# Two-layer decoder with cross-attention, routed experts and a ternary gated feed-forward

A Trainium2 kernel in raw Bass, and a series of changes to it. Each change is traced through the code, then its result is given.

The kernel runs three blocks in turn: `layer0_attention`, `experts` and `layer1`, each with one instruction stream per engine and explicit semaphores. The first block loads `X`, `CTX` and the weights, transposes the weights through PSUM, runs cross-attention over 16 batch entries in a software pipeline, and scatters each row to two expert regions of `slots_in`. The `experts` block walks `SLOT_TILES` tiles of 128 rows through load, transpose, two matmul steps and a store to `slots_out`, while it quantises and transposes the second layer's weights in the same bodies. `layer1` gathers the rows back, adds them to `X`, runs a second attention and the quantised gated feed-forward, and stores `out`. In the `experts` block, `run` issues the bodies, `stage` says which pipeline steps a body holds, and counts of tiles on semaphores order the engines.

## The inputs

The reference program's inputs, by name, type and shape:

~~~text
x: float32 [16, 128, 512]
ctx_512: float32 [16, 128, 128]
L0_xattn_Wq: float32 [512, 512]
L0_xattn_Wkv_expand: float32 [1024, 128]
L0_xattn_Wout: float32 [512, 512]
L0_ffn_Wg: float32 [8, 512]
L0_ffn_W1: float32 [8, 256, 512]
L0_ffn_W2: float32 [8, 512, 256]
L0_ffn_W3: float32 [8, 256, 512]
L0_ffn_bias: float32 [8]
L1_ffn_gate_w: float32 [2816, 512]
L1_ffn_down_w: float32 [512, 1408]
L1_ffn_gate_norm_w: float32 [512]
L1_ffn_down_norm_w: float32 [1408]
~~~

## The kernel

This version passes the check below. Parts that the changes do not touch are left out, as marked.

~~~python
from contextlib import ExitStack
import concourse.bass as bass
from concourse import mybir
P = 128
ALU = mybir.AluOpType
ACT = mybir.ActivationFunctionType
AX = mybir.AxisListType
F32 = mybir.dt.float32
BF16 = mybir.dt.bfloat16
I32 = mybir.dt.int32
U32 = mybir.dt.uint32
B = 16
H = 512
HC = H // P
L = 128
EPS = 1e-5
NH0, HD0 = 16, 32
E, FF = 8, 256
FC = FF // P
QH, KVH, HD1 = 32, 8, 16
GROUP = QH // KVH
INTER = 1408
IC = INTER // P
GATE_TILES = 2 * INTER // P
SLOT_TILES = (2 * B * P + E * (P - 1)) // P + 1
SLOT_TILES += SLOT_TILES % 2
SLOTS = SLOT_TILES * P
REGION = B * P + P
ZERO_ROW = E * REGION
NEG = -3.0e38
BIG = 3.0e38
ROUND = 12582912.0
GATE_ABS = GATE_TILES * H // B
DOWN_ABS = HC * INTER // B
CHUNKS = [(0, 512), (512, 512), (1024, 384)]
HG = 4
def need(eng, sem, value, alone=False):
    if isinstance(value, int) and value <= 0:
        return
    eng.wait_ge(sem, value)
    if alone and not isinstance(value, int):
        eng.nop(nofuse=True)
def at(t, i, *rest):
    if isinstance(i, int):
        return t[(slice(None), i) + rest]
    ap = t[(slice(None), bass.ds(i, 1)) + rest]
    n = len(ap.shape)
    names = " ".join("abcdef"[k] for k in range(n - 2))
    return ap.rearrange(f"p o {names} -> p (o a) {names[2:]}" if n > 2 else "p o -> p o")
def bodies(eng, count, body, head=1, tail=1):
    for b in range(2 * head):
        body(b, b % 2, b // 2)
    with eng.Fori(head, count // 2 - tail) as j:
        for p in range(2):
            body(j * 2 + p, p, j)
    for b in range(count - 2 * tail, count):
        body(b, b % 2, b // 2)
class Steps:
    def __init__(self, eng, sem, per=0, alone=False):
        self.eng, self.sem, self.per, self.alone, self.first, self.base, self.n = eng, sem, per, alone, 0, 0, 0
    def loop(self, per):
        self.first, self.per, self.alone = self.n, per, True
    def body(self, b):
        self.base, self.n = b * self.per + self.first, 0
# ... lines 65 to 68 left out
    def then(self, ins):
        need(self.eng, self.sem, self.mark(ins), self.alone)
    def end(self):
        rest = self.per - self.n
        assert rest >= 0, (self.n, self.per)
        if rest:
            self.eng.drain().then_inc(self.sem, rest)
        self.n = self.per
        self.eng.wait_ge(self.sem, self.base + self.n)
def decoder_kernel(nc, x, ctx, Wq, Wkv, Wout, Wg, W1, W2, W3, bias, gate_w, down_w, gnorm, dnorm, out):
    slots_in = nc.dram_tensor("slots_in", [ZERO_ROW + P, H], F32, kind="Internal").ap()
    slots_out = nc.dram_tensor("slots_out", [SLOTS, H], F32, kind="Internal").ap()
    with ExitStack() as stack:
        def sb(name, shape, dt=F32):
            return stack.enter_context(nc.sbuf_tensor(name, shape, dt))
        def sem(name):
            return stack.enter_context(nc.semaphore(name))
        m = {}
        m["X"] = sb("X", [P, B, H])
        m["CTX"] = sb("CTX", [P, B, L])
        m["ident"] = sb("ident", [P, P])
        m["identb"] = sb("identb", [P, P], BF16)
# ... lines 91 to 99 left out
        with ExitStack() as moe:
            m["first"] = []
            m["sem"] = lambda name: m["first"].append(moe.enter_context(nc.semaphore(name))) or m["first"][-1]
            m["W13T"] = moe.enter_context(nc.sbuf_tensor("W13T", [P, E, HC, 2 * FF], F32))
            m["W2T"] = moe.enter_context(nc.sbuf_tensor("W2T", [P, E, FC, H], F32))
            for name, shape, dt in (
# ... lines 106 to 109 left out
                    ("tri", [P, P], BF16), ("onesb", [P, P], BF16),
                    ("iota", [P, SLOT_TILES], F32), ("ebase", [P, E], F32)):
                m[name] = moe.enter_context(nc.sbuf_tensor(name, shape, dt))
            layer0_attention(nc, m, x, ctx, Wq, Wkv, Wout, Wg, W1, W2, W3, bias, gate_w, down_w, slots_in)
            m["sem"] = sem
            experts(nc, m, gate_w, down_w, slots_in, slots_out)
        layer1(nc, m, slots_out, gnorm, dnorm, out)
def layer0_attention(nc, m, x, ctx, Wq, Wkv, Wout, Wg, W1, W2, W3, bias, gate_w, down_w, slots_in):
    X, CTX, ident, identb = m["X"], m["CTX"], m["ident"], m["identb"]
    W13T, W2T, ones, half = m["W13T"], m["W2T"], m["ones"], m["half"]
    tri, onesb, cum, iota, ebase = m["tri"], m["onesb"], m["cum"], m["iota"], m["ebase"]
    SCALE = float(HD0) ** -0.5
    NB = B + 4
    RANK = 64
    with ExitStack() as stack:
        def sb(name, shape, dt=F32):
            return stack.enter_context(nc.sbuf_tensor("a_" + name, shape, dt))
        def sem(name):
            return m["sem"]("a_" + name)
        def bank(name):
            return stack.enter_context(nc.psum_tensor("a_" + name, [P, 512], F32))
# ... lines 131 to 136 left out
        wn = sb("wn", [P, 3, H])
        pre = W13T[:, 0:2, :, :].rearrange("p e c n -> p (e c) n")
        prekv = W13T[:, 2, 0:2, :].rearrange("p c (t n) -> p (c t) n", n=P)
        preg = W13T[0:E, 3, 0, :]
        zero = W2T[:, E - 1, FC - 1, :]
# ... lines 142 to 161 left out
        V = sb("V", [P, 2, NH0, HD0 + 1])
        mx = sb("mx", [P, 2, HG])
        spare = m["R"][:, 2 * (2 * HC * H + 2 * H):][:, 0:12 * H + 4 * P].bitcast(F32)
        D = spare[:, 0:2 * H].rearrange("p (g h k) -> p g h k", g=2, h=HG)
        PT = spare[:, 2 * H:4 * H].rearrange("p (g h k) -> p g h k", g=2, h=HG)
        On = spare[:, 4 * H:5 * H]
        OT = spare[:, 5 * H:6 * H].rearrange("p (c n) -> p c n", c=HC)
        cx = spare[:, 6 * H:6 * H + P]
        ctxT = spare[:, 6 * H + P:6 * H + 2 * P]
        rden = sb("rden", [P, 2, 8])
        st = sb("st", [P, 2, 6])
        mv1 = sb("mv1", [P, 2])
        rs1 = sb("rs1", [P, 1])
        mv2 = sb("mv2", [P, 2])
        rs2 = sb("rs2", [P, 1])
        S = [bank("S0"), bank("S1")]
        T = [bank("T0"), bank("T1")]
        Fb = bank("F")
        Dk = bank("Dk")
        O = [bank("O0"), bank("O1")]
        ld_x, ld_ctx, ld_w = [sem("ld_x0"), sem("ld_x1")], sem("ld_ctx"), sem("ld_w")
        ld_stage, ld_abs = sem("ld_stage"), sem("ld_abs")
        zeroed, filled = sem("zeroed"), sem("filled")
        consts, consts_dve = sem("consts"), sem("consts_dve")
        pre_t, pre_e = sem("pre_t"), sem("pre_e")
        front = ["xT", "cT", "K", "Q", "V"]
        att = ["T0", "T1", "T2", "T3", "W0", "W1", "W2"]
        tail = ["OT", "x2T"]
        ready = {k: sem("ready_" + k) for k in front + att + tail}
        evac = {k: sem("evac_" + k) for k in front + att + tail}
        s_done, s_max, s_sub, s_exp = sem("s_done"), sem("s_max"), sem("s_sub"), sem("s_exp")
        pv_done, o_done = sem("pv_done"), sem("o_done")
        rstd1_done, rstd2_done = sem("rstd1_done"), sem("rstd2_done")
# ... lines 195 to 202 left out
        def count(kind, b):
            return b + 1 if kind in front else b if kind in att else b - 1
# ... lines 205 to 212 left out
        def before(kind, b):
            r, i = where[kind]
            ks, back = ring[r], 2 if r == "T" else 1
            while True:
                i -= back
                if i < 0:
                    i, b = i + len(ks), b - 1
                if has(ks[i], b) or (isinstance(b, int) and b < 0):
                    return ks[i], b
        def tbank(kind, p):
            return T[(p * len(ring["T"]) + where[kind][1]) % 2]
        pre_jobs = [("q", r) for r in range(HC)] + [("kv", r) for r in range(2)] + [("o", r) for r in range(HC)] \
            + [("g", 0)]
        block = stack.enter_context(nc.Block())
        @block.sync
        def _(sp):
            sp.dma_start(X[:, 0:2, :], x[0:2].rearrange("b p d -> p b d")).then_inc(ld_x[0], 16)
            sp.dma_start(CTX[:], ctx.rearrange("b p d -> p b d")).then_inc(ld_ctx, 16)
            sp.dma_start(pre[:, 0:HC, :], Wq.rearrange("(t p) n -> p t n", p=P)).then_inc(ld_w, 16)
            sp.dma_start(prekv, Wkv.rearrange("(t p) n -> p t n", p=P)).then_inc(ld_w, 16)
            sp.dma_start(pre[:, HC:2 * HC, :], Wout.rearrange("(t p) n -> p t n", p=P)).then_inc(ld_w, 16)
            sp.dma_start(preg, Wg).then_inc(ld_w, 16)
            sp.dma_start(brow[:], bias.rearrange("(a n) -> a n", a=1).broadcast_to([P, E])).then_inc(ld_w, 16)
            sp.dma_start(X[:, 2:B, :], x[2:B].rearrange("b p d -> p b d")).then_inc(ld_x[1], 16)
            def body(b, p, j):
                e, e_half = j - 1 + p, 1 - p
                if has("W0", b):
                    need(sp, ready["W2"], b - 1)
                    rows = slice(e_half * P, (e_half + 1) * P)
                    if isinstance(e, int):
                        w1, w3, w2 = W1[e], W3[e], W2[e]
                    else:
                        w1, w3, w2 = (w[bass.ds(e, 1)].rearrange("o a b -> (o a) b") for w in (W1, W3, W2))
                    sp.dma_start(wn[:, 0, :], w1[rows, :]).then_inc(ld_stage, 16)
                    sp.dma_start(wn[:, 1, :], w3[rows, :]).then_inc(ld_stage, 16)
                    sp.dma_start(wn[:, 2, :].rearrange("p (t n) -> p t n", n=P),
                                 w2[:, rows].rearrange("(t p) n -> p t n", p=P)).then_inc(ld_stage, 16)
                if has("xT", b):
                    need(sp, abs_done, b)
                    gf = gate_w.rearrange("(p a) b -> p (a b)", p=P)
                    df = down_w.rearrange("(p a) b -> p (a b)", p=P)
                    sp.dma_start(absn[:, 0:GATE_ABS], gf[:, bass.ds(b * GATE_ABS, GATE_ABS)]).then_inc(ld_abs, 16)
                    sp.dma_start(absn[:, GATE_ABS:], df[:, bass.ds(b * DOWN_ABS, DOWN_ABS)]).then_inc(ld_abs, 16)
                if isinstance(b, int) and b == 1:
                    sp.wait_ge(zeroed, 1)
                    sp.dma_start(slots_in[ZERO_ROW:ZERO_ROW + P, :], zero).then_inc(filled, 16)
            bodies(sp, NB, body, head=2, tail=3)
            sp.wait_ge(filled, 16)
        @block.gpsimd
        def _(pool):
# ... lines 263 to 276 left out
            pool.memset(cum[:], 0.0).then_inc(consts, 1)
            pool.wait_ge(consts, 8)
            pool.affine_select(out=tri[:], in_=onesb[:], compare_op=ALU.is_ge, fill=0.0, base=-1,
                               pattern=[[1, P]], channel_multiplier=-1).then_inc(consts, 1)
            pool.wait_ge(consts, 9)
            def front(b):
                need(pool, ready["cT"], b, True)
                pool.tensor_copy(cx[:], at(CTX, b)).then_inc(cx_done, 1)
                need(pool, stats1, b + 1, True)
                need(pool, xn_done, b, True)
                step.then(pool.tensor_scalar(rs1[:], mv1[:, 1:2], EPS, None, ALU.add))
                pool.tensor_tensor(rs1[:], rs1[:], half[:], ALU.pow).then_inc(rstd1_done, 1)
            pool.wait_ge(ld_ctx, 16)
            front(0)
            step.loop(4)
            def body(b, p, j):
                step.body(b)
                if routed(b, 4):
                    need(pool, rk_done, b - 3, True)
                    pool.tensor_tensor(cum[:], cum[:], both[:], ALU.add).then_inc(counted, 1)
                    need(pool, row_done, b - 3, True)
                    need(pool, sent[p], 32 * (j - 2), True)
                    step.then(pool.tensor_copy(slot[:, p, :], rowf[:]))
                    for c in range(2):
                        pool.indirect_dma_start(out=slots_in, out_offset=bass.IndirectOffsetOnAxis(
                            ap=slot[:, p, c:c + 1], axis=0), in_=xn2[:, p, :], in_offset=None).then_inc(sent[p], 16)
                    pool.tensor_copy(m["row_in"][:, :, bass.ds(b - 4, 1)].rearrange("p c o -> p (c o)"), rowf[:]
                                     ).then_inc(slot_done, 1)
                if has("xT", b + 1):
                    front(b + 1)
                if has("OT", b):
                    need(pool, stats2, b - 1, True)
                    need(pool, xn2_done, b - 2, True)
                    step.then(pool.tensor_scalar(rs2[:], mv2[:, 1:2], EPS, None, ALU.add))
                    pool.tensor_tensor(rs2[:], rs2[:], half[:], ALU.pow).then_inc(rstd2_done, 1)
                if routed(b, 3):
                    need(pool, both_done, b - 2, True)
                    pool.tensor_copy(m["pick"][:, :, bass.ds(b - 3, 1), :].rearrange("p c o e -> p c (o e)"), pk[:]
                                     ).then_inc(kept, 1)
                    pool.tensor_copy(at(m["prob"], b - 3), pr[:]).then_inc(kept, 1)
                step.end()
            bodies(pool, NB, body, head=2, tail=3)
            for q in range(2):
                pool.wait_ge(sent[q], 32 * B // 2)
        @block.tensor
        def _(pe):
            pe.wait_ge(consts, 9)
            pe.wait_ge(ld_w, 80)
            for n, (kind, r) in enumerate(pre_jobs):
                if n >= 2:
                    pe.wait_ge(pre_e, n - 1)
                bk = T[n % 2]
                if kind == "g":
                    for c in range(HC):
                        last = pe.transpose(bk[:, c * E:(c + 1) * E], preg[:, c * P:(c + 1) * P], ident[0:E, 0:E])
                else:
                    for c in range(4):
                        src = (pre[:, r, c * P:(c + 1) * P] if kind == "q" else prekv[:, 4 * r + c, :] if kind == "kv"
                               else pre[:, HC + r, c * P:(c + 1) * P])
                        last = pe.transpose(bk[:, c * P:(c + 1) * P], src, ident[:])
                last.then_inc(pre_t, 1)
            pe.wait_ge(pre_e, len(pre_jobs))
            def free(kind, b):
                k, bb = before(kind, b)
# ... lines 341 to 387 left out
            def body(b, p, j):
# ... lines 389 to 457 left out
                if a:
                    weights(b, p, j, 2)
            bodies(pe, NB, body, head=2, tail=3)
        @block.scalar
        def _(act):
            for n, (kind, r) in enumerate(pre_jobs):
                act.wait_ge(pre_t, n + 1)
                bk = T[n % 2]
                if kind == "g":
                    dst, src = WgT[:], bk[:, 0:HC * E].rearrange("p (c e) -> p c e", c=HC)
                elif kind == "kv":
                    dst, src = WkvT[:, 4 * P * r:4 * P * (r + 1)], bk[:]
                else:
# ... lines 471 to 486 left out
            def weights(b, p, j, k):
                e, half_e = j - 1 + p, 1 - p
                if k == 2 and isinstance(b, int) and b == B:
                    act.wait_ge(filled, 16)
                if k < 2:
# ... lines 492 to 495 left out
            def body(b, p, j):
                a, f, t = has("T0", b), has("xT", b), has("OT", b)
                q = 1 - p
                if a:
                    take_probs(b, p, 0)
                if f:
                    need(act, ready["Q"], b)
                    take("xT", b, xT[:], chunked(tbank("xT", p)))
                    need(act, ready["V"], b)
                    take("cT", b, ctxT[:], Fb[:, 0:P])
                if a:
                    exps(b, 2)
                    take_probs(b, p, 1)
                if f:
                    take("K", b, kT[:, p], chunked(Fb))
                if a:
                    exps(b, 3)
                if t:
                    need(act, y_done, b - 2)
                    take("OT", b, OT, chunked(tbank("OT", p)))
                if a:
                    take_probs(b, p, 2)
                if f:
                    take("Q", b, qT[:, p], chunked(Fb))
                if a:
                    take_probs(b, p, 3)
                    weights(b, p, j, 0)
                if f:
                    exps(b + 1, 0)
                    need(act, pv_done, 4 * b - 4)
                    take("V", b, V[:, p, :, 0:HD0], Fb[:].rearrange("p (h d) -> p h d", h=NH0))
                if t:
                    need(act, r_done, b - 2)
                    take("x2T", b, x2T[:], chunked(tbank("x2T", p)))
                if f:
                    exps(b + 1, 1)
                if a:
                    weights(b, p, j, 1)
                if t:
                    act.wait_ge(r_done, b - 1)
                if routed(b, 3):
                    act.wait_ge(rank_done, b - 2)
                    need(act, row_done, b - 3)
                    act.copy(rk[:], Dk[:, RANK:RANK + E]).then_inc(rk_done, 1)
                if t:
                    need(act, both_done, b - 2)
                    act.activation(ex[:], Dk[:, 0:E], ACT.Exp, scale=-1.0).then_inc(ex_done, 1)
                if a:
                    weights(b, p, j, 2)
            bodies(act, NB, body, head=2, tail=3)
        @block.vector
        def _(dve):
# ... lines 548 to 576 left out
            def front(b):
                if isinstance(b, int) and b < 2:
                    dve.wait_ge(ld_x[b], 16)
                ln_stats(at(X, b), mv1[:], 0, stats1)
            def front_norm(b):
                need(dve, rstd1_done, b + 1)
                need(dve, ready["xT"], b)
                normalise(xn[:], at(X, b), mv1, rs1, xn_done)
            front(0)
            front_norm(0)
            dve.wait_ge(consts, 9)
            step.then(dve.tensor_tensor_scan(iota[:], ones[:, 0:SLOT_TILES], ones[:, 0:SLOT_TILES], -1.0,
                                             ALU.mult, ALU.add))
            step.then(dve.tensor_scalar(ebase[:], iota[:, 0:E], float(REGION), None, ALU.mult))
            dve.tensor_scalar(order[:], iota[:, 0:E], -1.0, float(E), ALU.mult, ALU.add).then_inc(consts_dve, 1)
            dve.wait_ge(ld_w, 80)
            step.loop(19)
            def pick(c):
                step.then(dve.tensor_reduce(best[:], score[:], AX.X, ALU.max))
                step.then(dve.scalar_tensor_tensor(mark[:], score[:], best[:], order[:], ALU.is_ge, ALU.mult))
                step.then(dve.tensor_reduce(best[:], mark[:], AX.X, ALU.max))
                step.then(dve.tensor_scalar(pk[:, c, :], mark[:], best[:], None, ALU.is_equal))
            def body(b, p, j):
                a, f, t, r = has("T0", b), has("xT", b), has("OT", b), routed(b, 3)
                step.body(b)
                if a:
                    softmax_head(b, 2)
                if routed(b, 4):
# ... lines 605 to 626 left out
                if f:
                    dve.wait_ge(ld_abs, 32 * (b + 1))
                    bb = bass.ds(b, 1)
                    step.mark(dve.tensor_reduce(m["absum"][:, 0, bb], absn[:, 0:GATE_ABS], AX.X, ALU.add,
                                                apply_absolute_value=True))
# ... lines 632 to 656 left out
                step.end()
            bodies(dve, NB, body, head=2, tail=3)
def experts(nc, m, gate_w, down_w, slots_in, slots_out):
    W13T, W2T, ones = m["W13T"], m["W2T"], m["ones"]
# ... lines 661 to 664 left out
    NB = SLOT_TILES + 2
    with ExitStack() as stack:
        def sb(name, shape, dt=F32):
            return stack.enter_context(nc.sbuf_tensor("e_" + name, shape, dt))
        def sem(name):
            return m["sem"]("e_" + name)
        def bank(name, dt=F32):
            return stack.enter_context(nc.psum_tensor("e_" + name, [P, 2048 // mybir.dt.size(dt)], dt))
# ... lines 673 to 681 left out
        zeros = sb("zeros", [P, H])
        over = sb("over", [1, SLOT_TILES, E])
        te = sb("te", [1, SLOT_TILES, E])
        who = sb("who", [1, SLOT_TILES])
        first = sb("first", [1, SLOT_TILES])
        start = sb("start", [1, SLOT_TILES], I32)
        which = sb("which", [1, SLOT_TILES], I32)
        asum = sb("asum", [P, 2])
        xg = sb("xg", [P, 2, H])
# ... lines 691 to 698 left out
        XB = [bank("X0"), bank("X1")]
        GB = bank("G")
        HB = [bank("H0"), bank("H1")]
        YB = [bank("Y0"), bank("Y1")]
        WB = bank("W", BF16)
        s_sum, s_cnt, s_rows, s_table, padded, steps = (
            sem(k) for k in ("sum", "cnt", "rows", "table", "padded", "steps"))
        ld_xg = [sem("ld_xg0"), sem("ld_xg1")]
        ld_wst = [sem("ld_wst0"), sem("ld_wst1")]
        x_t, x_e, h_done, silu_done, g_done, g_t, g_e, y_done, y_e = (
            sem(k) for k in ("x_t", "x_e", "h_done", "silu_done", "g_done", "g_t", "g_e", "y_done", "y_e"))
        stored = [sem("stored0"), sem("stored1")]
        wq_r, wq_m, wq_done, wq_t, wq_e = (sem(k) for k in ("wq_r", "wq_m", "wq_done", "wq_t", "wq_e"))
        def run(eng, body):
            jobs = GATE_TILES + IC
            assert GATE_TILES % 2 == 0 and jobs < SLOT_TILES
            for b in range(4):
                body(b, b % 2, b // 2, "gate")
            with eng.Fori(2, GATE_TILES // 2) as j:
                for p in range(2):
                    body(j * 2 + p, p, j, "gate")
            with eng.Fori(GATE_TILES // 2, jobs // 2) as j:
                for p in range(2):
                    body(j * 2 + p, p, j, "down")
            j = jobs // 2
            if jobs % 2:
                body(2 * j, 0, j, "down")
                body(2 * j + 1, 1, j, None)
                j += 1
            with eng.Fori(j, NB // 2 - 1) as j:
                for p in range(2):
                    body(j * 2 + p, p, j, None)
            for p in range(2):
                body(NB - 2 + p, p, NB // 2 - 1, None)
        def stage(b, k):
            return not isinstance(b, int) or 0 <= b - k < SLOT_TILES
        block = stack.enter_context(nc.Block())
        @block.sync
        def _(sp):
            for s in m["first"]:
                sp.sem_clear(s)
            def body(b, p, j, job):
                if job:
                    need(sp, wq_r, b - 1)
                    if job == "gate":
                        sp.dma_start(wst[:, p, :], gate_w[bass.ds(b * P, P), :]).then_inc(ld_wst[p], 16)
                    else:
                        sp.dma_start(wst[:, p, :].rearrange("p (t n) -> p t n", n=P),
                                     down_w[:, bass.ds((b - GATE_TILES) * P, P)].rearrange("(t p) n -> p t n", p=P)
                                     ).then_inc(ld_wst[p], 16)
                if stage(b, 0):
                    if isinstance(b, int) and b == 0:
                        sp.wait_ge(s_table, 2)
                        sp.wait_ge(padded, 16 * E)
                    need(sp, x_t, b - 1)
                    sp.nop(nofuse=True)
                    row = sp.value_load(start[0:1, bass.ds(b, 1)], min_val=0, max_val=ZERO_ROW)
                    sp.dma_start(xg[:, p, :], slots_in[bass.ds(row, P), :]).then_inc(ld_xg[p], 16)
                if stage(b, 3):
                    sp.wait_ge(y_e, b - 2)
                    sp.dma_start(slots_out[bass.ds((b - 3) * P, P), :], y[:, 1 - p, :]).then_inc(stored[1 - p], 16)
            run(sp, body)
            sp.wait_ge(y_e, SLOT_TILES)
            sp.dma_start(slots_out[(SLOT_TILES - 1) * P:, :], y[:, (SLOT_TILES - 1) % 2, :]
                         ).then_inc(stored[(SLOT_TILES - 1) % 2], 16)
            for p in range(2):
                sp.wait_ge(stored[p], 16 * SLOT_TILES // 2)
        @block.gpsimd
        def _(pool):
            pool.memset(zeros[:], 0.0).then_inc(s_rows, 1)
            pool.wait_ge(s_rows, 2)
            for e in range(E):
                pool.indirect_dma_start(out=slots_in, out_offset=bass.IndirectOffsetOnAxis(
                    ap=idx[:, e:e + 1], axis=0), in_=zeros[:], in_offset=None).then_inc(padded, 16)
            pool.wait_ge(padded, 16 * E)
        @block.tensor
        def _(pe):
            pe.matmul(XB[1][:, 0:E], m["onesb"][:], m["cum"][:], start=True, stop=True).then_inc(s_cnt, 1)
            pe.wait_ge(s_sum, 1)
            pe.matmul(YB[0][:, 0:2], ones[:], asum[:], start=True, stop=True).then_inc(s_cnt, 1)
            pe.wait_ge(s_table, 1)
            def expert(i):
                pe.nop(nofuse=True)
                return pe.value_load(which[0:1, bass.ds(i, 1)], min_val=0, max_val=E - 1)
            def body(b, p, j, job):
                if stage(b, 2):
                    pe.wait_ge(g_done, b - 1)
                    need(pe, g_e, b - 2)
                    for c in range(FC):
                        last = pe.transpose(GB[:, c * P:(c + 1) * P], g[:, p, c * P:(c + 1) * P], ident[:])
                    last.then_inc(g_t, 1)
                if stage(b, 0):
                    pe.wait_ge(ld_xg[p], 16 * (j + 1))
                    need(pe, x_e, b - 1)
                    for c in range(HC):
                        last = pe.transpose(XB[p][:, c * P:(c + 1) * P], xg[:, p, c * P:(c + 1) * P], ident[:])
                    last.then_inc(x_t, 1)
                if stage(b, 1):
                    pe.wait_ge(x_e, b)
                    need(pe, g_done, b - 2)
                    e = expert(b - 1)
                    for c in range(HC):
                        last = pe.matmul(HB[1 - p][:], xT[:, 1 - p, c, :], at(W13T, e, c), start=(c == 0),
                                         stop=(c == HC - 1))
                    last.then_inc(h_done, 1)
                if job:
                    pe.wait_ge(wq_done, b + 1)
                    need(pe, wq_e, b)
                    for c in range(4):
                        last = pe.transpose(WB[:, c * P:(c + 1) * P], wq[:, p, c * P:(c + 1) * P], identb[:])
                    last.then_inc(wq_t, 1)
                if stage(b, 2):
                    pe.wait_ge(g_e, b - 1)
                    need(pe, y_e, b - 2)
                    e = expert(b - 2)
                    for c in range(FC):
                        last = pe.matmul(YB[p][:], gT[:, c, :], at(W2T, e, c), start=(c == 0), stop=(c == FC - 1))
                    last.then_inc(y_done, 1)
            run(pe, body)
        @block.scalar
        def _(act):
            def body(b, p, j, job):
                if stage(b, 2):
                    act.wait_ge(g_t, b - 1)
                    need(act, y_done, b - 2)
                    act.copy(gT[:], GB[:, 0:FF].rearrange("p (c n) -> p c n", c=FC)).then_inc(g_e, 1)
                if stage(b, 0):
                    act.wait_ge(x_t, b + 1)
                    need(act, h_done, b - 1)
                    act.copy(xT[:, p], XB[p][:].rearrange("p (c n) -> p c n", c=HC)).then_inc(x_e, 1)
                if stage(b, 1):
                    act.wait_ge(h_done, b)
                    need(act, g_done, b - 1)
                    act.activation(sg[:], HB[1 - p][:, 0:FF], ACT.Silu).then_inc(silu_done, 1)
                if job:
                    act.wait_ge(wq_t, b + 1)
                    src = WB[:, 0:H]
                    if job == "gate":
                        act.copy(gateT[:, :, bass.ds(b * P, P)], src.rearrange("p (c n) -> p c n", c=HC)).then_inc(wq_e, 1)
                    else:
                        act.copy(at(downT, b - GATE_TILES), src).then_inc(wq_e, 1)
            run(act, body)
        @block.vector
        def _(dve):
# ... lines 843 to 853 left out
            def over_tiles(t):
                return t[0:1, None, :].broadcast_to([1, SLOT_TILES, E])
            then(dve.tensor_tensor(over[:], over_tiles(upto), iota[0:1, :, None].broadcast_to([1, SLOT_TILES, E]),
                                   ALU.is_le))
            step.mark(dve.tensor_reduce(who[:], over[:], AX.X, ALU.add))
            then(dve.tensor_tensor(te[:], over[:], over_tiles(tiles), ALU.mult))
            dve.tensor_scalar(which[:], who[:], float(E - 1), None, ALU.min).then_inc(s_table, 1)
            then(dve.tensor_reduce(first[:], te[:], AX.X, ALU.add))
            then(dve.tensor_tensor(first[:], iota[0:1, :], first[:], ALU.subtract))
# ... lines 863 to 881 left out
            def body(b, p, j, job):
                if job:
                    k = 0 if job == "gate" else 1
                    dve.wait_ge(ld_wst[p], 16 * (j + 1))
                    need(dve, wq_done, b)
                    dve.tensor_scalar(wr[:], wst[:, p, :], m["wscale"][:, k:k + 1], ROUND, ALU.mult,
                                      ALU.add).then_inc(wq_r, 1)
                    dve.wait_ge(wq_r, b + 1)
                    need(dve, wq_t, b - 1)
                    dve.tensor_scalar(wr[:], wr[:], -ROUND, 1.0, ALU.add, ALU.min).then_inc(wq_m, 1)
                    dve.wait_ge(wq_m, b + 1)
                    dve.tensor_scalar(wq[:, p, :], wr[:], -1.0, None, ALU.max).then_inc(wq_done, 1)
                if stage(b, 1):
                    dve.wait_ge(silu_done, b)
                    need(dve, g_t, b - 2)
                    dve.tensor_tensor(g[:, 1 - p, :], HB[1 - p][:, FF:2 * FF], sg[:], ALU.mult).then_inc(g_done, 1)
                if stage(b, 2):
                    dve.wait_ge(y_done, b - 1)
                    need(dve, stored[p], 16 * (j - 1))
                    dve.tensor_copy(y[:, p, :], YB[p][:]).then_inc(y_e, 1)
            run(dve, body)
def layer1(nc, m, slots_out, gnorm, dnorm, out):
    X, CTX, ident, identb, half = m["X"], m["CTX"], m["ident"], m["identb"], m["half"]
    gateT = m["R"][:, 0:HC * 2 * INTER].rearrange("p (c n) -> p c n", c=HC)
    downT = m["R"][:, HC * 2 * INTER:].rearrange("p (c n) -> p c n", c=IC)
    SCALE = float(HD1) ** -0.5
    NB = B + 4
    SLOT = 32
    HV = HD1 + 1
    OH = QH // 2
    with ExitStack() as stack:
        def sb(name, shape, dt=F32):
            return stack.enter_context(nc.sbuf_tensor("c_" + name, shape, dt))
        def sem(name):
            return m["sem"]("c_" + name)
        def bank(name):
            return stack.enter_context(nc.psum_tensor("c_" + name, [P, 512], F32))
# ... lines 919 to 926 left out
        V = sb("V", [P, 2, KVH, SLOT])
        D = sb("D", [P, 2, HG, P])
        mx = sb("mx", [P, 2, HG])
        PB = sb("PB", [P, 2, HG, P])
        PT = sb("PT", [P, 2, HG, P])
# ... lines 932 to 957 left out
        S = [bank("S0"), bank("S1")]
        T = [bank("T0"), bank("T1")]
        O = [bank("O0"), bank("O1")]
        GB, UB = bank("G"), bank("U")
        ld_g = sem("ld_g")
        gathered = [sem("gathered0"), sem("gathered1")]
        stored = [sem("stored0"), sem("stored1")]
        kinds = ["T0", "T1", "kT", "q0", "T2", "q1", "xqT", "T3", "T4", "hTa", "T5", "hTb", "T6", "T7"]
        delay = {k: 1 for k in kinds}
# ... lines 967 to 980 left out
        def stage(b, k):
            return not isinstance(b, int) or 0 <= b - k < B
        def before(kind, b):
            i = kinds.index(kind)
            while True:
                i -= 2
                if i < 0:
                    i, b = i + len(kinds), b - 1
                if stage(b, delay[kinds[i]]) or (isinstance(b, int) and b < 0):
                    return kinds[i], b
        def tbank(kind):
            return T[kinds.index(kind) % 2]
        block = stack.enter_context(nc.Block())
        @block.sync
        def _(sp):
            sp.dma_start(g1[:], gnorm.rearrange("(a n) -> a n", a=1).broadcast_to([P, H])).then_inc(ld_g, 16)
            sp.dma_start(g2[:], dnorm.rearrange("(a n) -> a n", a=1).broadcast_to([P, INTER])).then_inc(ld_g, 16)
            def body(b, p, j):
                if stage(b, 4):
                    sp.wait_ge(out_done, b - 3)
                    sp.dma_start(out[bass.ds(b - 4, 1)].rearrange("o p d -> (o p) d"), xo[:, p, :]
                                 ).then_inc(stored[p], 16)
            bodies(sp, NB, body, head=2, tail=3)
            for p in range(2):
                sp.wait_ge(stored[p], 16 * B // 2)
        @block.gpsimd
        def _(pool):
            step = Steps(pool, pool_steps, alone=True)
            def gather(b, p):
                need(pool, x3_done, b - 1, True)
                pool.tensor_copy(slot[:, p, :], m["pos"][:, :, bass.ds(b, 1)].rearrange("p c o -> p (c o)")
                                 ).then_inc(slot_set, 1)
                need(pool, slot_set, b + 1, True)
                for c in range(2):
                    pool.indirect_dma_start(out=yg[:, p, c, :], out_offset=None, in_=slots_out,
                                            in_offset=bass.IndirectOffsetOnAxis(
                                                ap=slot[:, p, c:c + 1], axis=0)).then_inc(gathered[p], 16)
            def residual(b, k):
                need(pool, o_done, 2 * b - 1 + k, True)
                xb = X[:, b - 1, k * 256:(k + 1) * 256] if isinstance(b, int) else (
                    X[:, bass.ds(b - 1, 1), k * 256:(k + 1) * 256].rearrange("p o n -> p (o n)"))
                pool.tensor_tensor(xb, xb, On[:, k * 256:(k + 1) * 256], ALU.add).then_inc(x4_done, 1)
            def weighted(b, n):
# ... lines 1024 to 1045 left out
            def body(b, p, j):
                f, a, u, d, e = (stage(b, k) for k in range(5))
                step.body(b)
                if f:
                    need(pool, pv_done, 8 * b - 8, True)
                    pool.tensor_copy(V[:, p, :, 0:HD1],
                                     at(CTX, b).rearrange("p (k d) -> p k d", d=HD1)).then_inc(v_done, 1)
                if d:
                    c2, v2, r2, f2 = (hn[:, k:k + 1] for k in range(4))
                    need(pool, mh_done, b - 3, True)
                    step.then(pool.tensor_tensor(c2, dqg[:, 1 - p, 0:1], dqg[:, 1 - p, 1:2], ALU.mult))
                    step.then(pool.tensor_tensor(v2, c2, c2, ALU.mult))
                if u:
                    need(pool, stats4, b - 1, True)
                    need(pool, mq_done, b - 2, True)
                    r, v, f3, g = (nrm[:, k:k + 1] for k in range(4))
                    step.then(pool.tensor_scalar(v, mv4[:, 1:2], EPS, None, ALU.add))
                    step.then(pool.tensor_tensor(r, v, half[:], ALU.pow))
                    step.then(pool.tensor_tensor(f3, r, r, ALU.mult))
                    step.then(pool.tensor_scalar(f3, f3, mv4[:, 1:2], EPS, ALU.mult, ALU.add))
                    step.then(pool.tensor_tensor(f3, f3, half[:], ALU.pow))
                    pool.tensor_tensor(g, r, f3, ALU.mult).then_inc(nrm_done, 1)
                if d:
                    need(pool, ss_done, b - 2, True)
                    step.then(pool.tensor_scalar(v2, v2, ss[:], 1.0 / INTER, ALU.mult, ALU.mult))
                    step.then(pool.tensor_scalar(v2, v2, EPS, None, ALU.add))
                    step.then(pool.tensor_tensor(r2, v2, half[:], ALU.pow))
                    pool.tensor_tensor(f2, r2, c2, ALU.mult).then_inc(hn_done, 1)
                if d:
                    need(pool, mh_done, b - 2, True)
                    pool.tensor_scalar(hg[:], hg[:], ah[:, 2:3], ROUND, ALU.mult, ALU.add).then_inc(hr_done, 1)
                if stage(b + 1, 0):
                    gather(b + 1, 1 - p)
                if u:
                    weighted(b, 0)
                if a:
                    residual(b, 0)
                if u:
                    weighted(b, 1)
                if stage(b + 1, 0):
                    front(b + 1)
                if u:
                    weighted(b, 2)
                if a:
                    residual(b, 1)
                step.end()
            bodies(pool, NB, body, head=2, tail=3)
        @block.tensor
        def _(pe):
# ... lines 1095 to 1143 left out
            def up(b, n):
                lo, size = CHUNKS[n]
                need(pe, h_done, 3 * (b - 2) + n)
                if n == 0 and stage(b, 4):
                    pe.wait_ge(out_done, b - 3)
                for c in range(HC):
# ... lines 1150 to 1161 left out
            def body(b, p, j):
# ... lines 1163 to 1165 left out
                def slot_of(g):
                    if g + 2 < KVH:
                        ahead = (b, p, g + 2) if a else None
                    else:
                        ahead = (b + 1, 1 - p, g + 2 - KVH) if f else None
                    outputs = a and g > 0
                    if ahead:
                        scores_wait(*ahead)
# ... lines 1174 to 1219 left out
                if a:
                    pv_wait(b, 7)
                    for j in range(HG):
                        pv(p, 7, j)
            bodies(pe, NB, body, head=2, tail=3)
        @block.scalar
        def _(act):
# ... lines 1227 to 1232 left out
            def body(b, p, j):
# ... lines 1234 to 1300 left out
                exps(9)
            bodies(act, NB, body, head=2, tail=3)
        @block.vector
        def _(dve):
            step = Steps(dve, dve_steps, alone=True)
            dve.wait_ge(ld_g, 32)
            def front(b, p, j):
                xf = at(X, b)
                dve.wait_ge(gathered[p], 32 * (j + 1))
                dve.scalar_tensor_tensor(xf, yg[:, p, 0, :], m["wt"][:, 0, bass.ds(b, 1)], xf, ALU.mult,
                                         ALU.add).then_inc(x3_a, 1)
                dve.wait_ge(x3_a, b + 1)
                dve.scalar_tensor_tensor(xf, yg[:, p, 1, :], m["wt"][:, 1, bass.ds(b, 1)], xf, ALU.mult,
                                         ALU.add).then_inc(x3_done, 1)
                need(dve, x3_done, b + 1, True)
                step.then(dve.bn_stats(st[:, 1, :], xf))
                need(dve, rs3_done, b, True)
                dve.bn_aggr(mv3[:], st[:, 1, :]).then_inc(stats3, 1)
            front(0, 0, 0)
            step.loop(15)
            def body(b, p, j):
# ... lines 1322 to 1344 left out
                def gated(n):
# ... lines 1346 to 1350 left out
                    need(dve, h_done, k)
                    if n == 0 and d:
                        dve.wait_ge(ss_done, b - 2)
                        dve.wait_ge(hg_done, 3 * (b - 2))
# ... lines 1355 to 1409 left out
                if e:
                    dve.wait_ge(down_done, b - 3)
                    need(dve, stored[p], 16 * (j - 2))
                    dve.scalar_tensor_tensor(xo[:, p, :], UB[:], dqd[:, 1 - p:2 - p], at(X, b - 4), ALU.mult,
                                             ALU.add).then_inc(out_done, 1)
# ... lines 1415 to 1430 left out
                step.end()
            bodies(dve, NB, body, head=2, tail=3)
_INS = ['x', 'ctx_512', 'L0_xattn_Wq', 'L0_xattn_Wkv_expand', 'L0_xattn_Wout', 'L0_ffn_Wg', 'L0_ffn_W1', 'L0_ffn_W2',
        'L0_ffn_W3', 'L0_ffn_bias', 'L1_ffn_gate_w', 'L1_ffn_down_w', 'L1_ffn_gate_norm_w', 'L1_ffn_down_norm_w']
def kernel(**inputs):
    import numpy as np
    import concourse.bacc as bacc
    from concourse import mybir as _mybir
# ... lines 1439 to 1441 left out
    for name in _INS:
        a = np.ascontiguousarray(inputs[name])
        arrays[f"in_{name}"] = a
        args[name] = nc.dram_tensor(f"in_{name}", a.shape, _mybir.dt.from_np(a.dtype), kind="ExternalInput").ap()
    out = nc.dram_tensor("out", (B, P, H), _mybir.dt.float32, kind="ExternalOutput").ap()
# ... lines 1447 to 1453 left out
~~~

## The check

Each version is built for the chip and then run in the instruction-level simulator with its race detector on. The run must end, and the outputs must be finite and agree with the reference within bounds. A version can fail by a data race (a PSUM bank conflict among them), a semaphore race, a deadlock, NaN or inf, wrong values, a read of memory that it has not written, or a refusal by the build. The simulator fills memory that was never written with NaN and refuses most reads of bytes that still belong to an earlier tile.

## Change 1, to the kernel above

~~~diff
--- before.py
+++ after.py
@@ -749,10 +749,11 @@
                 if stage(b, 0):
                     if isinstance(b, int) and b == 0:
                         sp.wait_ge(s_table, 2)
-                        sp.wait_ge(padded, 16 * E)
                     need(sp, x_t, b - 1)
                     sp.nop(nofuse=True)
+                    e = sp.value_load(which[0:1, bass.ds(b, 1)], min_val=0, max_val=E - 1)
                     row = sp.value_load(start[0:1, bass.ds(b, 1)], min_val=0, max_val=ZERO_ROW)
+                    sp.wait_ge(padded, 16 * (e + 1))
                     sp.dma_start(xg[:, p, :], slots_in[bass.ds(row, P), :]).then_inc(ld_xg[p], 16)
                 if stage(b, 3):
                     sp.wait_ge(y_e, b - 2)
~~~

The change drops the sync engine's single wait for all of `padded` and, before each load into `xg`, reads the tile's expert from `which` and waits for `padded` to reach `16 * (e + 1)`. Two things are to be checked: whether `which` is complete when `value_load` reads it, and whether `padded` at that value means the indirect DMAs up to expert `e` have landed in `slots_in`.

`which` has 40 entries, all written by one vector instruction that ends in `.then_inc(s_table, 1)`. The tensor engine waits for `s_table` at 1 and then loads from `which` in `expert`. The sync engine waits for 2 in its first body, and its later bodies follow that wait in the same stream. So `e` is a finished value from 0 to 7.

The pool engine issues eight indirect DMAs in `for e in range(E)`, each with `.then_inc(padded, 16)`. Its wait on `padded` stands after the loop, for 128, so all eight can be in flight together. The Trainium skill's page "DMA: Bandwidth & Descriptors" states that 16 engines each post a +1 and that a later DMA's early completions can fill an earlier one's count when they share a semaphore.

When tile 0 belongs to expert 0, `sp.wait_ge(padded, 16 * (e + 1))` asks for 16, which any of the eight DMAs can supply. The wait is a semaphore race, and `xg` can be loaded from rows whose zeros have not landed.

Verdict: it fails with a semaphore race.

Result: the version failed with a semaphore race.

~~~text
SemaphoreRace: SP (I-10082) waits for semaphore $173 e_padded >= 16, which can be met by Pool (I-3945) (incremented it to 16) and also by Pool (I-3966) (incremented it to 128): on hardware the wait may pass after either.
~~~

## Change 2, to the kernel above

~~~diff
--- before.py
+++ after.py
@@ -179,7 +179,8 @@
         Fb = bank("F")
         Dk = bank("Dk")
         O = [bank("O0"), bank("O1")]
-        ld_x, ld_ctx, ld_w = [sem("ld_x0"), sem("ld_x1")], sem("ld_ctx"), sem("ld_w")
+        ld_x, ld_ctx = [sem("ld_x0"), sem("ld_x1")], [sem("ld_ctx0"), sem("ld_ctx1")]
+        ld_wq, ld_wkv, ld_w = sem("ld_wq"), sem("ld_wkv"), sem("ld_w")
         ld_stage, ld_abs = sem("ld_stage"), sem("ld_abs")
         zeroed, filled = sem("zeroed"), sem("filled")
         consts, consts_dve = sem("consts"), sem("consts_dve")
@@ -227,12 +228,13 @@
         @block.sync
         def _(sp):
             sp.dma_start(X[:, 0:2, :], x[0:2].rearrange("b p d -> p b d")).then_inc(ld_x[0], 16)
-            sp.dma_start(CTX[:], ctx.rearrange("b p d -> p b d")).then_inc(ld_ctx, 16)
-            sp.dma_start(pre[:, 0:HC, :], Wq.rearrange("(t p) n -> p t n", p=P)).then_inc(ld_w, 16)
-            sp.dma_start(prekv, Wkv.rearrange("(t p) n -> p t n", p=P)).then_inc(ld_w, 16)
+            sp.dma_start(pre[:, 0:HC, :], Wq.rearrange("(t p) n -> p t n", p=P)).then_inc(ld_wq, 16)
+            sp.dma_start(prekv, Wkv.rearrange("(t p) n -> p t n", p=P)).then_inc(ld_wkv, 16)
+            sp.dma_start(CTX[:, 0:1, :], ctx[0:1].rearrange("b p d -> p b d")).then_inc(ld_ctx[0], 16)
             sp.dma_start(pre[:, HC:2 * HC, :], Wout.rearrange("(t p) n -> p t n", p=P)).then_inc(ld_w, 16)
             sp.dma_start(preg, Wg).then_inc(ld_w, 16)
             sp.dma_start(brow[:], bias.rearrange("(a n) -> a n", a=1).broadcast_to([P, E])).then_inc(ld_w, 16)
+            sp.dma_start(CTX[:, 1:B, :], ctx[1:B].rearrange("b p d -> p b d")).then_inc(ld_ctx[1], 16)
             sp.dma_start(X[:, 2:B, :], x[2:B].rearrange("b p d -> p b d")).then_inc(ld_x[1], 16)
             def body(b, p, j):
                 e, e_half = j - 1 + p, 1 - p
@@ -286,8 +288,9 @@
                 need(pool, xn_done, b, True)
                 step.then(pool.tensor_scalar(rs1[:], mv1[:, 1:2], EPS, None, ALU.add))
                 pool.tensor_tensor(rs1[:], rs1[:], half[:], ALU.pow).then_inc(rstd1_done, 1)
-            pool.wait_ge(ld_ctx, 16)
+            pool.wait_ge(ld_ctx[0], 16)
             front(0)
+            pool.wait_ge(ld_ctx[1], 16)
             step.loop(4)
             def body(b, p, j):
                 step.body(b)
@@ -321,8 +324,9 @@
         @block.tensor
         def _(pe):
             pe.wait_ge(consts, 9)
-            pe.wait_ge(ld_w, 80)
             for n, (kind, r) in enumerate(pre_jobs):
+                if r == 0 and kind != "g":
+                    pe.wait_ge(*{"q": (ld_wq, 16), "kv": (ld_wkv, 16), "o": (ld_w, 48)}[kind])
                 if n >= 2:
                     pe.wait_ge(pre_e, n - 1)
                 bk = T[n % 2]
@@ -589,7 +593,7 @@
                                              ALU.mult, ALU.add))
             step.then(dve.tensor_scalar(ebase[:], iota[:, 0:E], float(REGION), None, ALU.mult))
             dve.tensor_scalar(order[:], iota[:, 0:E], -1.0, float(E), ALU.mult, ALU.add).then_inc(consts_dve, 1)
-            dve.wait_ge(ld_w, 80)
+            dve.wait_ge(ld_w, 48)
             step.loop(19)
             def pick(c):
                 step.then(dve.tensor_reduce(best[:], score[:], AX.X, ALU.max))
~~~

The change reorders the start-up loads, splits `CTX` into two loads, gives `Wq`, `Wkv` and both `CTX` parts their own semaphores, and moves the waits accordingly. Two things are to be checked: whether every transpose in `pre_jobs` runs after the load of its part of `pre`, `prekv` or `preg`, and whether every read of `CTX` and `brow` follows a wait that covers its load.

`pre_jobs` holds four `q` jobs, two `kv`, four `o` and one `g`. The tensor engine waits at `r == 0` of the first three kinds: `ld_wq` for 16, `ld_wkv` for 16, `ld_w` for 48. The first two semaphores have one load each, and `ld_w` has three, `Wout`, `Wg` and `bias`, so every value is a full total. The `g` job reads `preg` after the `o` wait, which already includes `Wg`.

`pool.wait_ge(ld_ctx[0], 16)` precedes `front(0)`, whose `pool.tensor_copy(cx[:], at(CTX, b))` reads entry 0, the part loaded into `CTX[:, 0:1, :]`. `pool.wait_ge(ld_ctx[1], 16)` precedes the loop, where `front(b + 1)` reads the entries from 1 up, loaded into `CTX[:, 1:B, :]`. In `layer1` the copy out of `CTX` into `V` is on the pool engine again, behind both waits. `brow` is one of the three loads on `ld_w`, and `dve.wait_ge(ld_w, 48)` before `step.loop(19)` waits for all three. Each load is covered by a wait for its semaphore's whole count.

Verdict: it passes the check.

Result: the version passed the check.

## Change 3, on top of change 2

~~~diff
--- before.py
+++ after.py
@@ -22,8 +22,7 @@
 INTER = 1408
 IC = INTER // P
 GATE_TILES = 2 * INTER // P
-SLOT_TILES = (2 * B * P + E * (P - 1)) // P + 1
-SLOT_TILES += SLOT_TILES % 2
+SLOT_TILES = (2 * B * P + E * (P - 1)) // P
 SLOTS = SLOT_TILES * P
 REGION = B * P + P
 ZERO_ROW = E * REGION
@@ -729,11 +728,11 @@
                 body(2 * j, 0, j, "down")
                 body(2 * j + 1, 1, j, None)
                 j += 1
-            with eng.Fori(j, NB // 2 - 1) as j:
+            with eng.Fori(j, SLOT_TILES // 2) as j:
                 for p in range(2):
                     body(j * 2 + p, p, j, None)
-            for p in range(2):
-                body(NB - 2 + p, p, NB // 2 - 1, None)
+            for b in range(SLOT_TILES // 2 * 2, NB):
+                body(b, b % 2, b // 2, None)
         def stage(b, k):
             return not isinstance(b, int) or 0 <= b - k < SLOT_TILES
         block = stack.enter_context(nc.Block())
@@ -766,7 +765,7 @@
             sp.dma_start(slots_out[(SLOT_TILES - 1) * P:, :], y[:, (SLOT_TILES - 1) % 2, :]
                          ).then_inc(stored[(SLOT_TILES - 1) % 2], 16)
             for p in range(2):
-                sp.wait_ge(stored[p], 16 * SLOT_TILES // 2)
+                sp.wait_ge(stored[p], 16 * len(range(p, SLOT_TILES, 2)))
         @block.gpsimd
         def _(pool):
             pool.memset(zeros[:], 0.0).then_inc(s_rows, 1)
~~~

The change lowers `SLOT_TILES` from 40 to 39, ends the last `Fori` of `run` at `SLOT_TILES // 2`, unrolls the remaining bodies, and counts the final `stored` waits by parity. Two things are to be checked: whether 39 tiles hold every possible split of the routed rows over `E` experts, and whether the bodies, `stage` tests and `stored` counts fit an odd tile count.

`2 * B * P` is 4096 routed rows and `E * (P - 1)` is 1016, and 5112 // 128 is 39. An expert with n rows takes at most (n + 127) / 128 tiles, so eight experts take at most 39.94 together. A whole number of tiles cannot exceed 39, so every split fits.

`NB` becomes 41, and `jobs` is 33, below 39. `run` issues bodies 0 to 33, then `Fori(17, 19)` issues 34 to 37, and the tail issues 38, 39 and 40 with `p` 0, 1, 0 and `j` 19, 19, 20. Inside the loops `b` ends at 37, so assuming every stage there is right. Body 38 loads the last tile, 38; body 39 gives it stage 1 and body 40 stage 2.

Stage 3 in bodies 3 to 40 stores tiles 0 to 37, and the store after `run(sp, body)` sends tile 38 on `stored[0]`. Even tiles number 20 and odd tiles 19. `len(range(p, SLOT_TILES, 2))` gives 20 and 19, so the waits for 320 and 304 equal the totals.

Verdict: it passes the check.

Result: the version passed the check.

## Change 4, on top of change 2

~~~diff
--- before.py
+++ after.py
@@ -753,10 +753,11 @@
                 if stage(b, 0):
                     if isinstance(b, int) and b == 0:
                         sp.wait_ge(s_table, 2)
-                        sp.wait_ge(padded, 16 * E)
                     need(sp, x_t, b - 1)
                     sp.nop(nofuse=True)
+                    e = sp.value_load(which[0:1, bass.ds(b, 1)], min_val=0, max_val=E - 1)
                     row = sp.value_load(start[0:1, bass.ds(b, 1)], min_val=0, max_val=ZERO_ROW)
+                    sp.wait_ge(padded, 16 * (e + 1))
                     sp.dma_start(xg[:, p, :], slots_in[bass.ds(row, P), :]).then_inc(ld_xg[p], 16)
                 if stage(b, 3):
                     sp.wait_ge(y_e, b - 2)
~~~

The change replaces the sync engine's one wait for all zero-row writes by a wait per tile, on `padded` at a value computed from the expert read out of `which`. Two things are to be checked: whether a partial count of `padded` shows that expert `e`'s rows of `slots_in` are written, and whether `s_table` orders the write of `which` before the sync engine's `value_load`.

Eight indirect DMAs write `zeros` to the rows that `idx[:, e:e + 1]` names, and each raises `padded` by 16, to 128 in all. They are issued back to back, with the pool engine's wait for `16 * E` only after the last. The Trainium skill's page "DMA: Bandwidth & Descriptors" says that each of 16 engines adds 1 as its own share lands and that an intermediate value does not tell which bytes have landed. Two completions from each of the eight DMAs already make 16 while no DMA is finished.

`e + 1` runs from 1 to 8, so the new wait asks for 16 up to 128. When tile 0 is expert 0's, it asks for 16, which the first DMA or the last can meet. Only 128 would show that a given expert's rows are written.

`which` is written by one vector instruction with `.then_inc(s_table, 1)`. The tensor engine reads it after `s_table` reaches 1, and the sync engine waits for 2 first, so `e` itself is sound. The wait on `padded` is a semaphore race, and the load into `xg` can run before its zero rows exist.

Verdict: it fails with a semaphore race.

Result: the version failed with a semaphore race.

~~~text
SemaphoreRace: SP (I-10089) waits for semaphore $176 e_padded >= 16, which can be met by Pool (I-3952) (incremented it to 16) and also by Pool (I-3973) (incremented it to 128): on hardware the wait may pass after either.
~~~

## Change 5, to the kernel above

~~~diff
--- before.py
+++ after.py
@@ -589,7 +589,7 @@
                                              ALU.mult, ALU.add))
             step.then(dve.tensor_scalar(ebase[:], iota[:, 0:E], float(REGION), None, ALU.mult))
             dve.tensor_scalar(order[:], iota[:, 0:E], -1.0, float(E), ALU.mult, ALU.add).then_inc(consts_dve, 1)
-            dve.wait_ge(ld_w, 80)
+            dve.wait_ge(ld_w, 48)
             step.loop(19)
             def pick(c):
                 step.then(dve.tensor_reduce(best[:], score[:], AX.X, ALU.max))
~~~

The change lowers the vector engine's wait on `ld_w` from 80 to 48, while the five loads that raise `ld_w` and the tensor engine's wait stay as they were. Two things are to be checked: whether the vector engine's reads of `brow` are ordered after its load has landed, and whether `ld_w` at 48 is a valid point to wait on with five loads sharing it.

Five loads raise `ld_w` by 16 each, in the order `Wq`, `Wkv`, `Wout`, `Wg`, `bias`, to 80 in all. The load into `brow` is the fifth, and 48 is the worth of three. Even with loads landing in issue order, 48 would be reached while `preg` and `brow` were outstanding. The tensor engine's `pe.wait_ge(ld_w, 80)` precedes its first transpose, so vector work that consumes its products comes after all five loads. That order comes through other semaphores; this wait gives `brow` none.

The sync engine issues the five loads with no wait between them. The Trainium skill's page "DMA: Bandwidth & Descriptors" states that completion is not FIFO per issuing engine, and that a hardware-generated DMA on k engines adds 16 − k at once. `preg` has 8 partitions, so k is 8 and 8 counts arrive ahead of its data.

The value 48 can therefore come from the first three loads, the last three, or a mixture. `dve.wait_ge(ld_w, 48)` names no definite set of landed loads, which is a semaphore race.

Verdict: it fails with a semaphore race.

Result: the version failed with a semaphore race.

~~~text
SemaphoreRace: DVE (I-2403) waits for semaphore $105 a_ld_w >= 48, which can be met by SP (I-54) (incremented it to 16), SP (I-55) (incremented it to 32), SP (I-56) (incremented it to 48) and also by SP (I-56) (incremented it to 48), SP (I-57) (incremented it to 64), SP (I-58) (incremented it to 80): on hardware the wait may pass after either.
~~~

## Change 6, on top of change 3

~~~diff
--- before.py
+++ after.py
@@ -22,7 +22,8 @@
 INTER = 1408
 IC = INTER // P
 GATE_TILES = 2 * INTER // P
-SLOT_TILES = (2 * B * P + E * (P - 1)) // P
+SLOT_TILES = (2 * B * P + E * (P - 1)) // P + 1
+SLOT_TILES += SLOT_TILES % 2
 SLOTS = SLOT_TILES * P
 REGION = B * P + P
 ZERO_ROW = E * REGION
~~~

The change returns `SLOT_TILES` to the formula that rounds up to an even 40, keeping the unrolled tail of `run` and the per-parity `stored` counts. Two things are to be checked: whether the `Fori` bound and the tail loop together issue every body up to `NB` once, and whether the final `stored` waits equal the stores of each parity at 40 tiles.

The formula gives 5112 // 128 + 1 = 40, already even, so `SLOT_TILES` is 40 and `NB` is 42. With `jobs` at 33, `run` issues bodies 0 to 33 and leaves `j` at 17. `Fori(17, 20)` issues 34 to 39, and `range(40, 42)` issues 40 and 41 with `p` 0 and 1 and `j` 20. The largest `b` in the loop is 39, and 39 - 0 is below 40, so all stages are valid there. Body 40 drops stage 0; body 41 keeps stages 2 and 3.

Stage 3 in bodies 3 to 41 stores tiles 0 to 38, each raising `stored[1 - p]`, the parity of tile `b - 3`: 20 even tiles and 19 odd. The store after `run(sp, body)` sends tile 39 on `stored[1]`, the twentieth. Both final waits are 16 * 20 = 320, the exact totals.

The added tile stays in bounds: `slots_out`, `which` and `start` are sized from `SLOT_TILES`, `ALU.min` caps `which` at 7, and `slots_in` has `ZERO_ROW + P` rows for a `row` of at most `ZERO_ROW`.

Verdict: it passes the check.

Result: the version passed the check.
